# A change to a kernel

A Trainium2 kernel in raw Bass. Each change is traced through the code before it is run; then its result is given, and at the end why.

## The inputs

The reference program's inputs, by name, type and shape:

~~~text
L0_attn_x: float32 [32, 256, 128]
L0_attn_Wq: float32 [128, 128]
L0_attn_bq: float32 [128]
L0_attn_Wk: float32 [128, 128]
L0_attn_bk: float32 [128]
L0_attn_Wv: float32 [128, 128]
L0_attn_bv: float32 [128]
L0_attn_Wo: float32 [128, 128]
L0_attn_bo: float32 [128]
L0_attn_prior_lambda: float32 []
L0_ffn_gate_w: float32 [12, 128]
L0_ffn_expert_bias: float32 [12]
L0_ffn_w1: float32 [8, 256, 128]
L0_ffn_w2: float32 [8, 128, 256]
~~~

## The kernel

This version passes the check below. Parts that the changes do not touch are left out, as marked.

~~~python
from contextlib import ExitStack
import concourse.bass as bass
from concourse import mybir
F32 = mybir.dt.float32
F32R = mybir.dt.float32r
BF16 = mybir.dt.bfloat16
I32 = mybir.dt.int32
ALU = mybir.AluOpType
ACT = mybir.ActivationFunctionType
AX = mybir.AxisListType
P = 128
def wait(eng, sem, value):
    if not (isinstance(value, int) and value <= 0):
        eng.wait_ge(sem, value)
# ... lines 15 to 21 left out
def build(nc, x, wq, bq, wk, bk, wv, bv, wo, bo, lam, gate, ebias, w1, w2, ident, tri, prior, out, reach):
    N, D = x.shape
    E = gate.shape[1]
    FE = w1.shape[1] // 256
    L = prior.shape[0]
# ... lines 27 to 35 left out
    DENSE = (1, 7)
# ... lines 37 to 40 left out
    TS = max(n for _, n in SEG)
    GS = 256
# ... lines 43 to 64 left out
    ROUTED = [q for q in range(NSEG) if q not in DENSE]
# ... lines 66 to 68 left out
    chunks = [(n + 3) // 4 for n in tiles]
# ... lines 70 to 74 left out
    _, DE = counted(DENSE, [n // 2 for n in tiles])
    LB, _ = counted(DENSE, chunks)
    K0 = through(chunks)
    KB, KE = counted(ROUTED, chunks)
    H0 = through((n + 7) // 8 for n in tiles)
    OFF = [tiles[0] if q == 1 else 0 for q in range(NSEG)]
    def chunk(q, k):
        return 4 * k, min(4 * k + 4, tiles[q])
# ... lines 83 to 88 left out
    def added(b, step, q, t0, t1, each=1):
        for i, t in enumerate(range(t0, t1)):
# ... lines 91 to 103 left out
    def plan(nxt):
        if not nxt:
            return {}
        nk = chunks[nxt]
# ... lines 108 to 126 stand in the diff
    ROOM = {q: (CAP[q], NTH[q] % 2) for q in ROUTED}
    xg_all = {(n, i): nc.dram_tensor(f"xg{n}_{i}", (n * GS, 2 * D), BF16).ap() for n, i in sorted(set(ROOM.values()))}
    yg_all = {(n, i): nc.dram_tensor(f"yg{n}_{i}", (n * GS + 16, D), F32).ap() for n, i in sorted(set(ROOM.values()))}
    kq_kept = nc.dram_tensor("kq_kept", (P, 4, L), BF16).ap()
    PARTS = {room: {ROOM[3]: 2, ROOM[4]: 5}.get(room, 1) for room in ROOM.values()}
    xg = {q: xg_all[ROOM[q]] for q in ROUTED}
    yg = {q: yg_all[ROOM[q]] for q in ROUTED}
    with ExitStack() as ctx:
        def sb(name, shape, dt=F32):
            return ctx.enter_context(nc.sbuf_tensor(name, shape, dt))
        def sem(name):
            return ctx.enter_context(nc.semaphore(name))
        x_all = sb("x_all", [P, TILES * D])
        big = sb("big", [P, 2 * YB * D])
        w1_f = big[:, 0:FE * 256].rearrange("p (e f) -> p e f", f=256)
        y_back = big[:].rearrange("p (t c d) -> p t c d", c=2, d=D)
# ... lines 143 to 148 stand in the diff
        tri_f = sb("tri_f", [P, P])
        tri_h = sb("tri_h", [P, P], BF16)
        ones_h = sb("ones_h", [P, P], BF16)
        zeros = sb("zeros", [P, 2 * D], BF16)
        rank = sb("rank", [P, E])
        first_slot = sb("first_slot", [P, NG])
        neg_half = sb("neg_half", [P, TS])
        stats = sb("stats", [P, TS, 6])
# ... lines 157 to 161 left out
        xt_f = sb("xt_f", [P, 2, 4 * P])
        logits = sb("logits", [P, TS, E])
        masked = sb("masked", [P, TS, E])
        eq = sb("eq", [P, TS, E])
        ranked = sb("ranked", [P, TS, E])
# ... lines 167 to 170 left out
        hot0 = sb("hot0", [P, TS, E])
        hot1 = sb("hot1", [P, TS, E])
        chosen = sb("chosen", [P, E, TS + 1], BF16)
        earlier = sb("earlier", [P, E, TS + 1], BF16)
        go_on = sb("go_on", [P, E, TS + 1], BF16)
# ... lines 176 to 178 left out
        ND = max(tiles[q] for q in DENSE)
        mix = sb("mix", [P, ND, E])
# ... lines 181 to 194 left out
        base = sb("base", [P, E])
# ... lines 196 to 227 left out
        a_xt_hi = sb("a_xt_hi", [P, L], BF16)
        a_xt_lo = sb("a_xt_lo", [P, L], BF16)
        kq_hi = sb("kq_hi", [P, 2, L], BF16)
        kq_lo = sb("kq_lo", [P, 2, L], BF16)
        k_op = sb("k_op", [P, 2, G, L], BF16)
        q_in = sb("q_in", [P, 2, G, L], BF16)
        q_op = sb("q_op", [P, G, L], BF16)
# ... lines 235 to 237 left out
        ot_sb = sb("ot_sb", [P, 2, L])
        rden = sb("rden", [P, KT, H])
        o_n = sb("o_n", [P, KT, D])
        o_t = sb("o_t", [P, L])
        bias_parts = sb("bias_parts", [P, 3, D], BF16)
        three_rows = sb("three_rows", [P, P], BF16)
        banks = ctx.enter_context(nc.psum_tensor("banks", [P, 8, 512], F32))
        x_in = [sem(f"x_in{s}") for s in range(HALF)]
        consts_in, w1_in, w2_in, gate_in, attn_in = (
            sem("consts_in"), sem("w1_in"), sem("w2_in"), sem("gate_in"), sem("attn_in"))
        zero_in = {k: sem(f"zero_in{k[0]}_{k[1]}") for k in xg_all}
        out_stored = sem("out_stored")
        pool_set, dve_set, pool_split, ffn_ready, tri_ready, attn_ready, attn_pool_ready = (
            sem("pool_set"), sem("dve_set"), sem("pool_split"), sem("ffn_ready"), sem("tri_ready"), sem("attn_ready"),
# ... lines 252 to 261 stand in the diff
            "up_done h_ready down_done y_ready").split()}
        scattered = [sem(f"scattered{i}") for i in range(2)]
        cols_in = [sem(f"cols_in{i}") for i in range(RX // 2)]
        y_out = [sem(f"y_out{i}") for i in range(RY // 2)]
        gathered = [sem(f"gathered{t}") for t in range(YB)]
        kq_in = [sem(f"kq_in{i}") for i in range(2)]
        kq_out = sem("kq_out")
        combined, dense_added = sem("combined"), sem("dense_added")
        A = {n: sem(f"a_{n}") for n in (
            "stats_done var_ready rstd_ready rstd_step norm_step xn_ready xn_turned xt_hi_ready xt_ready "
# ... lines 272 to 274 left out
            "on_turned o_ready2 proj_done x_added").split()}
# ... lines 276 to 278 left out
        def tile_cols(t, n=1):
            return x_all[:, bass.ds(t * D, n * D)]
        block = ctx.enter_context(nc.Block())
        @block.sync
        def _(sp):
# ... lines 284 to 288 left out
            def clear(n, i, part=0):
# ... lines 290 to 292 left out
                rows = xg_all[n, i].rearrange("(n p) c -> p n c", p=P)
                k = 2 * n // PARTS[n, i]
                sp.dma_start(rows[:, part * k:part * k + k, :], bc(zeros[:], 1, k)).then_inc(zero_in[n, i], 16)
            load_x(0)
            sp.dma_start(ident_f[:], ident).then_inc(consts_in, 16)
            sp.dma_start(tri_f[:], tri).then_inc(consts_in, 16)
            sp.dma_start(gate_t[:], gate).then_inc(gate_in, 16)
            sp.dma_start(ebias_b[:], ebias.broadcast_to([P, E])).then_inc(gate_in, 16)
# ... lines 301 to 314 left out
            for r in range(3):
                sp.dma_start(band[32 * r:32 * r + 32, :],
                             prior[L // 2 - 32:L // 2, L // 2 - 32 - reach:L // 2 + reach]).then_inc(attn_in, 16)
            clear(*ROOM[2])
            def load_cols(q, g):
# ... lines 320 to 323 left out
                if pair >= RX // 2:
                    sp.wait_ge(C["up_done"], LAST[pair - RX // 2])
                sp.dma_start_transpose(x_cols[:, pair % (RX // 2), :, 0:both * GS],
                                       xg[q][g * GS:(g + both) * GS, :]).then_inc(cols_in[pair % (RX // 2)], 16)
            def store_y(q, g):
# ... lines 329 to 333 left out
                wait(sp, C["y_ready"], GB[q] + g + both)
                rows = yg[q][g * GS:(g + both) * GS, :]
# ... lines 336 to 359 left out
            def keep_rows(b):
# ... lines 361 to 363 left out
                for part, rows in enumerate((kq_hi, kq_lo)):
                    sp.dma_start(kq_kept[:, 2 * part:2 * part + 2, :], rows[:]).then_inc(kq_out, 16)
# ... lines 366 to 402 left out
        U, Y, GR, GD, TF = (0, 1), (2, 3), 4, 5, 7
        ST, MX, PV, M = (0, 1), (2, 3, 4), 5, (6, 7)
# ... lines 405 to 407 left out
        def ranks_of():
            return banks[:, RB, 0:E * (TS + 1)].rearrange("p (e t) -> p e t", e=E)
        @block.tensor
        def _(pe):
            def turn_tokens(q, k):
                m = K0[q] + k
                wait(pe, R["xn_ready"], m + 1)
                wait(pe, R["xtf_ready"], m)
                t0, t1 = chunk(q, k)
# ... lines 417 to 434 stand in the diff
                if q == 0:
                    pe.wait_ge(tri_ready, 1)
                pe.matmul(banks[:, RB, 0:E * (TS + 1)], ones_h[:], earlier[:].rearrange("p e t -> p (e t)"),
                          start=True, stop=False, skip_group_check=True)
                pe.matmul(ranks_of()[:, :, 0:nt], tri_h[:], chosen[:, :, 1:nt + 1],
                          start=False, stop=True, skip_group_check=True).then_inc(R["ranked_done"], 1)
            def route(q):
# ... lines 442 to 451 stand in the diff
                count_ranks(q)
                if q == 0:
                    pe.wait_ge(ffn_ready, 1)
# ... lines 455 to 461 left out
            def up(q, g, e):
# ... lines 463 to 465 left out
                wait(pe, C["h_ready"], n - 1)
                hi, lo = (x_cols[:, m // 2 % (RX // 2), part, bass.ts(m % 2, GS)] for part in range(2))
                first_layer(n, hi, lo, e)
            def first_layer(n, hi, lo, e):
                for c in range(2):
                    o = banks[:, U[n % 2], bass.ts(c, GS)]
                    w_hi = w_all[:, bass.ds(e + c * P, P)]
                    w_lo = w_all[:, bass.ds(e + 256 + c * P, P)]
                    pe.matmul(o, w_hi, hi, start=True, stop=False)
                    pe.matmul(o, w_hi, lo, start=False, stop=False)
                    mm = pe.matmul(o, w_lo, hi, start=False, stop=True)
                mm.then_inc(C["up_done"], 1)
            def dense_up(q, g):
# ... lines 479 to 481 left out
                wait(pe, C["h_ready"], n - 1)
                first_layer(n, xd_hi[:, bass.ts(g // FE, GS)], xd_lo[:, bass.ts(g // FE, GS)], g % FE * WE)
            def dense_down(q, g):
                down(q, g, g % FE * WE)
            def dense_experts(q, begun=0, nxt=None):
                for g in range(groups[q] + 2):
                    if begun <= g < groups[q]:
                        dense_up(q, g)
# ... lines 490 to 499 stand in the diff
                n = GB[q] + g
                wait(pe, C["h_ready"], n + 1)
                m = g + (EB[q] if q not in DENSE else EE[6] if q == 7 else 0)
                if g % 2 == 0:
                    wait(pe, C["y_ready"], n - 2 if g else n - 1)
                for c in range(2):
                    w = w_all[:, bass.ds(e + 512 + 2 * c * P, 2 * P)].bitcast(F32)
                    for j in range(2):
                        o = banks[:, Y[m // 2 % 2], bass.ts(2 * (m % 2) + j, P)]
                        mm = pe.matmul(o, h_f[:, n % 4, bass.ds(c * GS + j * P, P)], w, start=c == 0 and j == 0,
                                       stop=c == 1, skip_group_check=True)
                mm.then_inc(C["down_done"], 1)
# ... lines 512 to 514 left out
            def experts(q, nxt=None, b=None, held=None):
                ng = groups[q]
                at = plan(nxt)
                begun = 0 if held is None else 2
                held = held or first_owners(q)
                for g in range(ng + 2):
# ... lines 521 to 525 left out
                        held.update(zip(range(g + 1, g + 9), load_owners(q, g + 1)))
                    if 2 <= g < ng + 2:
                        down(q, g - 2, held.pop(g - 2))
                    for what, i in at.get(g, ()):
# ... lines 530 to 535 stand in the diff
                    if q == 0 and g == 1:
                        turn_tokens_of(0)
                    if q == 0 and g == 3:
                        count_ranks(2)
# ... lines 540 to 543 left out
                    if q == 0 and g == 11:
                        pe.wait_ge(R["xtf_ready"], K0[3])
# ... lines 546 to 555 left out
            def banks_back(q, nxt=None):
                pe.wait_ge(C["h_ready"], GE[q])
                pe.wait_ge(C["y_ready"], GE[q])
                if nxt:
                    pe.wait_ge(R["xtf_ready"], K0[nxt + 1])
                    pe.wait_ge(R["ranks_read"], NTH[nxt] + 1)
            pe.wait_ge(zeros_ready, 1)
# ... lines 563 to 569 stand in the diff
                wait(pe, A["x_added"], b - 3)
                for t in range(KT):
                    mm = pe.transpose(banks[:, MB(b), bass.ts(t, P)], a_xn[:, t, :], ident_f[:])
                mm.then_inc(A["xn_turned"], 1)
            def project(b):
                wait(pe, A["xt_ready"], b + 1)
                for which, w_hi, w_lo in ((0, wq_hi, wq_lo), (1, wk_hi, wk_lo)):
                    o = banks[:, MB(b), bass.ts(which, L)]
# ... lines 578 to 581 left out
                    mm = pe.matmul(o, w_lo[:], a_xt_hi[:], start=False, stop=True)
                mm.then_inc(A["kq_done"], 1)
            def values(b):
                wait(pe, A["xt_ready"], b + 1)
                wait(pe, A["shift_ready"], 2 * b - 1)
                for t in range(KT):
                    o = banks[:, M[1], bass.ts(t, P)]
                    pe.matmul(o, a_xt_hi[:, bass.ts(t, P)], wv_hi[:], start=True, stop=False)
                    pe.matmul(o, a_xt_hi[:, bass.ts(t, P)], wv_lo[:], start=False, stop=False)
                    mm = pe.matmul(o, a_xt_lo[:, bass.ts(t, P)], wv_hi[:], start=False, stop=True)
                mm.then_inc(A["v_done"], 1)
            def raw_half(rb, par, v, k):
                gp, qt, j = raw_tile(v)
                r, g = 32 * j, 2 * gp + k
                return pe.matmul(banks[:, MX[(16 * rb + v) % 3], bass.ts(k, L)],
                                 q_in[r:r + 32, par, g, bass.ts(qt, P)], k_op[r:r + 32, par, g, :],
                                 start=k == 0, stop=True, skip_group_check=True)
            def score_half(b, par, u, k):
                gp, kt, j = u // 8, u % 8 // 4, u % 4
                r, g = 32 * j, 2 * gp + k
                return pe.matmul(banks[:, ST[u % 2], bass.ts(k, L)], k_op[r:r + 32, par, g, bass.ts(kt, P)],
# ... lines 603 to 625 left out
            def prior_to_scores(b, u0):
                for u in (u0, u0 + 1):
                    for r in range(4):
                        mm = add_band(ST[u % 2], u % 8 // 4, r)
                    mm.then_inc(A["st_done"], 1)
            def prior_to_raws(rb, v0):
                for v in (v0, v0 + 1):
                    for r in range(4):
                        mm = add_band(MX[(16 * rb + v) % 3], raw_tile(v)[1], r)
                    mm.then_inc(A["raw_done"], 1)
            def weighted(b, par, w):
# ... lines 637 to 643 left out
                for j in range(J):
                    v = v_op[:, par, kt, J * k + j].rearrange("p s c -> p (s c)")[:, bass.ds(16 * gp, 32)]
                    mm = pe.matmul(banks[32 * j:32 * j + 32, PV, bass.ts(k, L)], v,
                                   probs[:, w // 2 % 2, j, bass.ts(k, L)],
                                   start=w == 0, stop=gp == 1 and kt == 1, skip_group_check=True)
                mm.then_inc(A["pv_done"], 1)
            def turn_cols(b, par, gp):
                wait(pe, A["cols_ready"], 2 * b + gp + 1)
                o = banks[:, M[1], :].bitcast(BF16)
                for k in range(2):
                    for qt in range(KT):
                        mm = pe.transpose(o[:, bass.ts(2 * k + qt, P)],
                                          max_cols[:, gp, k, qt].rearrange("p j c -> p (j c)"), ident_h[:])
                mm.then_inc(A["cols_turned"], 1)
            def turn(b, par, ahead=True, main=True, behind=True, then=None, held=None):
                nxt = 1 - par
                for s in range(8):
# ... lines 661 to 690 left out
                    if s == 4:
                        if main:
                            weighted(b, par, 2)
                        if behind:
# ... lines 695 to 697 left out
                            for qt in range(KT):
                                for k in range(2):
                                    mm = pe.transpose(banks[:, M[1], bass.ts(2 * qt + k, P)],
                                                      ot_sb[:, k, bass.ts(qt, P)], ident_f[:])
                            mm.then_inc(A["ot_turned"], 1)
                    if s == 5:
                        if main:
                            weighted(b, par, 3)
                        if behind:
                            wait(pe, A["o_ready"], b)
                            for t in range(KT):
                                mm = pe.transpose(banks[:, M[1], bass.ts(t, P)], o_n[:, t, :], ident_f[:])
                            mm.then_inc(A["on_turned"], 1)
                    if s == 6:
                        if main:
                            weighted(b, par, 4)
                        if behind:
# ... lines 715 to 717 left out
                            for t in range(KT):
                                o = banks[:, M[0], bass.ts(t, P)]
                                pe.matmul(o, three_rows[:], bias_parts[:, 2, :], start=True, stop=False)
                                mm = pe.matmul(o, o_t[:, bass.ts(t, P)], wstage[:, 3, :], start=False, stop=True)
                            mm.then_inc(A["proj_done"], 1)
# ... lines 723 to 738 left out
            turn(-1, 1, main=False, behind=False)
            turn(0, 0, behind=False)
            held = None
            for b in range(1, NBATCH):
# ... lines 743 to 746 left out
                then = PHASES.get(b + 1, (None,))[0]
                held = first_owners(then) if then else None
                turn(b, b % 2, ahead=b < NBATCH - 1, then=then, held=held)
            turn(NBATCH, 0, ahead=False, main=False)
            experts(6, 7)
            dense_experts(7)
        @block.scalar
        def _(act):
# ... lines 755 to 761 stand in the diff
                t0, t1 = chunk(q, k)
                turned = banks[:, TF, 0:(t1 - t0) * P]
                if q not in DENSE:
                    act.activation(xt_f[:, m % 2, 0:(t1 - t0) * P], turned, ACT.Copy).then_inc(R["xtf_ready"], 1)
                    return
                if q == 7:
# ... lines 768 to 773 stand in the diff
                nt = SEG[q][1]
                act.activation(tanh_gap[:, 0:nt], gap[:, 0:nt], ACT.Tanh, scale=0.5).then_inc(R["tanh_ready"], 1)
# ... lines 776 to 783 stand in the diff
                xt = tile_cols(SEG[q][0] + t)
                act.activation(xt, xt, ACT.Identity, bias=z_bias[:, q % 2, t:t + 1],
                               scale=z_scale[:, q % 2, t:t + 1]).then_inc(R["zero_added"], 1)
            def by_parity(ap, slots=False):
                return ap.rearrange("p (c s j) -> p c j s" if slots else "p (c j s) -> p c j s", c=2, j=2)
            def silu(q, g):
                n = GB[q] + g
                wait(act, C["up_done"], n + 1)
                wait(act, C["down_done"], n - 3)
                u, f = banks[:, U[n % 2], :], h_f[:, n % 4, :]
                if q not in DENSE:
                    u, f = by_parity(u, True), by_parity(f)
                act.activation(f, u, ACT.Silu).then_inc(C["h_ready"], 1)
            def dense_experts(q, zero=(), nxt=None):
                for g in range(groups[q] + 2):
# ... lines 799 to 802 left out
                    if g == 2 and q == 1:
                        for t in range(tiles[1]):
                            add_zero_expert(1, t)
# ... lines 806 to 814 stand in the diff
                if g % 2 == 0 and g + 1 < groups[q]:
                    return
                both = g % 2 + 1
                wait(act, C["down_done"], n + 1)
                wait(act, y_out[m // 2 % (RY // 2)], 16 * (m // RY))
                first = m - g % 2
                act.activation(y_rows[:, first % RY:first % RY + both].rearrange("p a j d -> p (a j d)"),
                               banks[:, Y[m // 2 % 2], 0:both * GS], ACT.Copy).then_inc(C["y_ready"], both)
            def experts(q, nxt=None, zero=()):
                ng = groups[q]
                at = plan(nxt)
                for g in range(ng + 2):
# ... lines 827 to 830 left out
                            add_zero_expert(*i)
                    if 2 <= g < ng + 2:
                        take_y(q, g - 2)
# ... lines 834 to 839 stand in the diff
                        token_cols_of(0)
                    if q == 0 and g == 2:
                        weigh(2)
# ... lines 843 to 849 left out
            def high_weights():
                act.wait_ge(w1_in, 16)
                act.activation(wv4[:, :, 0:256], w1_f, ACT.Copy).then_inc(high_ready, 1)
            high_weights()
            route(0)
            def token_cols_of(b):
                wait(act, A["xn_turned"], b + 1)
                wait(act, A["v_done"], b)
                act.activation(a_xt_hi[:], banks[:, MB(b), 0:L], ACT.Copy).then_inc(A["xt_hi_ready"], 1)
            def high_part(b):
                wait(act, A["kq_done"], b + 1)
                wait(act, kq_out, 32 * b)
                act.activation(kq_hi[:].rearrange("p w c -> p (w c)"), banks[:, MB(b), :],
                               ACT.Copy).then_inc(A["kq_hi_ready"], 1)
            def turn(b, par, ahead=True, main=True, behind=True, zero=None):
                for s in range(8):
                    if s == 2 and behind:
                        wait(act, A["pv_done"], 8 * b)
                        wait(act, A["ot_turned"], b - 1)
                        act.activation(ot_sb[:].rearrange("p k c -> p (k c)"),
                                       banks[:, PV, :], ACT.Copy).then_inc(A["ot_ready"], 1)
                    for u in (2 * s, 2 * s + 1):
                        if main:
# ... lines 873 to 875 left out
                            act.activation(probs[:, four % 2, u % 4, :], banks[:, ST[u % 2], :],
                                           ACT.Exp).then_inc(A["exp_done"], 1)
                    if zero:
                        q, t0, t1 = zero
                        for t in range(t0 + s * (t1 - t0) // 8, t0 + (s + 1) * (t1 - t0) // 8):
# ... lines 881 to 885 left out
                    if s == 5 and behind:
                        wait(act, A["on_turned"], b)
                        wait(act, A["proj_done"], b - 1)
                        act.activation(o_t[:], banks[:, M[1], 0:L], ACT.Copy).then_inc(A["o_ready2"], 1)
            dense_experts(1, [(0, t) for t in range(tiles[0])], 2)
            experts(0)
            turn(-1, 1, main=False, behind=False, zero=ZERO[-1])
            turn(0, 0, behind=False)
            for b in range(1, NBATCH):
                if b in PHASES:
                    experts(*PHASES[b])
                turn(b, b % 2, ahead=b < NBATCH - 1, zero=ZERO.get(b))
            turn(NBATCH, 0, ahead=False, main=False)
            experts(6, 7, [(7, t) for t in range(tiles[7])])
            dense_experts(7)
# ... lines 901 to 906 stand in the diff
            pool.memset(base[:], FAR)
            pool.memset(ones_h[:], 1.0)
            pool.memset(chosen[:], 0.0)
# ... lines 910 to 912 left out
            pool.iota(rank[:], pattern=[[-1, E]], base=E, channel_multiplier=0,
# ... lines 914 to 916 left out
            pool.memset(go_on[:, :, 0:1], 0.0)
            pool.memset(q_in[:], 0.0).then_inc(pool_set, 1)
            pool.memset(max_cols[:], 0.0)
# ... lines 920 to 925 stand in the diff
                pool.tensor_scalar(var_eps[:, half], meanvar[:, half, 1], EPS, 1.0, ALU.add,
                                   ALU.mult).then_inc(R["eps_added"], 1)
                pool.wait_ge(R["eps_added"], H0[q] + h + 1)
                pool.tensor_tensor(rstd[:, half], var_eps[:, half], neg_half[:, half],
                                   ALU.pow).then_inc(R["rstd_done"], 1)
            def token_root_all(q):
                nh = (SEG[q][1] + 7) // 8
                pool.wait_ge(R["aggr_done"], H0[q] + nh)
                whole = slice(OFF[q], OFF[q] + SEG[q][1])
                pool.tensor_scalar(var_eps[:, whole], meanvar[:, whole, 1], EPS, 1.0, ALU.add,
                                   ALU.mult).then_inc(R["eps_added"], nh)
                pool.wait_ge(R["eps_added"], H0[q] + nh)
                pool.tensor_tensor(rstd[:, whole], var_eps[:, whole], neg_half[:, whole],
                                   ALU.pow).then_inc(R["rstd_done"], nh)
# ... lines 940 to 945 left out
            def scatter_rows(q, t0, t1, paced=None):
                if t0 == 0:
                    if q != 2:
                        pool.wait_ge(R["split_done"], KE[q])
# ... lines 950 to 952 left out
                    wait(pool, C["up_done"], GE[used[-1]] if used else 0)
                for t in range(t0, t1):
                    if q == 2 and t % 4 == 0:
                        pool.wait_ge(R["split_done"], KB[q] + t // 4 + 1)
                    for c in range(2):
                        pace(paced, c)
                        pool.indirect_dma_start(
                            xg[q], bass.IndirectOffsetOnAxis(slots[:, q % 4, c, t:t + 1], 0),
                            xs[:, NTH[q] % 2, t, :], None, bounds_check=CAP[q] * GS - 1,
                            oob_is_err=False).then_inc(scattered[NTH[q] % 2], 16)
            def gather_rows(q, t0, t1, paced=None):
# ... lines 964 to 966 left out
                wait(pool, combined, TB[q] + t1 - YB)
                for t in range(t0, t1):
                    for c in range(2):
                        pace(paced, c)
                        i = (TB[q] + t) % YB
                        pool.indirect_dma_start(
                            y_back[:, i, c, :], None, yg[q],
                            bass.IndirectOffsetOnAxis(slots[:, q % 4, c, t:t + 1], 0)).then_inc(gathered[i], 16)
            def attention_constants():
                n = [0]
                def done(ins):
                    n[0] += 1
                    ins.then_inc(pool_split, 1)
                    pool.wait_ge(pool_split, n[0])
                def split(hi, lo, src):
                    done(pool.tensor_copy(hi, src))
                    return pool.tensor_tensor(lo, src, hi, ALU.subtract)
                pool.wait_ge(attn_in, 192)
                done(pool.tensor_scalar(wq_s[:], wstage[:, 0, :], QSCALE, 1.0, ALU.mult, ALU.mult))
                split(wq_hi[:], wq_lo[:], wq_s[:])
                split(wk_hi[:], wk_lo[:], wstage[:, 1, :])
                split(wv_hi[:], wv_lo[:], wstage[:, 2, :]).then_inc(attn_pool_ready, 1)
            def root(S, b, n, ve, rs, mv):
# ... lines 990 to 993 left out
                wait(pool, S["xn_ready"], b)
                pool.tensor_tensor(rs[:], ve[:], neg_half[:, 0:n], ALU.pow).then_inc(S["rstd_ready"], 1)
            def norm_apply(S, b, tile0, n, mv, rs, dst):
                wait(pool, S["var_ready"], b + 1)
                wait(pool, S["xn_turned"], b)
# ... lines 999 to 1002 left out
                pool.tensor_tensor(dst[:], dst[:], bc(rs[:], 2, D), ALU.mult).then_inc(S["xn_ready"], 1)
            def batch_norm(b):
                if b >= KT + 1:
                    pool.wait_ge(A["cols_ready"], 2 * (b - 2) + 1)
                root(A, b, KT, a_var_eps, a_rstd, a_meanvar)
                norm_apply(A, b, KT * b, KT, a_meanvar, a_rstd, a_xn)
            def spread(rows, q, t0, t1, b, steps, first=0):
                n = 2 * (t1 - t0)
                normed = b + (first > 5)
                for t in range(t0, t1):
                    at = [first + (2 * (t - t0) + c) * steps // n for c in range(2)]
                    if normed * 8 + 6 <= b * 8 + at[0] and normed + 3 < NBATCH:
                        batch_norm(normed + 3)
                        normed += 1
                    same = at[0] == at[1]
                    counts = [16 * b + 2 * at[0] + (1 if same else 2), 16 * b + 2 * at[1] + 2]
                    rows(q, t, t + 1, (A["st_done"], *counts))
                if normed * 8 + 6 <= b * 8 + first + steps and normed + 3 < NBATCH:
                    batch_norm(normed + 3)
            def beside_block(rows, q, t0, t1, block, done="y_ready", root=None, over=None):
                n = 2 * (t1 - t0)
                g0, ng = over or (1, groups[block])
                halves = list(range((SEG[root][1] + 7) // 8)) if root else []
                for i, t in enumerate(range(t0, t1)):
                    after = [g0 + (2 * i + c) * ng // n for c in range(2)]
                    while halves and after[1] > 2 * halves[0]:
                        token_root(root, halves.pop(0))
                    rows(q, t, t + 1, (C[done], GB[block] + after[0], GB[block] + after[1]))
            def norm_turns(b0, b1):
                for b in range(b0, b1):
# ... lines 1033 to 1042 stand in the diff
            gather_rows(0, 0, 4)
            batch_norm(2)
            for b, t0, t1 in ((0, 10, 13), (1, 13, 17), (2, 17, 21)):
                spread(gather_rows, 0, 4 + 2 * b, 6 + 2 * b, b, 4)
                spread(scatter_rows, 2, t0, t1, b, 4, 4)
            spread(scatter_rows, 2, 21, 24, 3, 4)
            norm_turns(3, 4)
            gather_rows(0, 10, 12)
            token_roots(3)
            t0 = 0
            for b in range(4, 15):
                t1 = t0 + (3 if b in (6, 10) else 2)
                spread(gather_rows, 2, 2 * b - 8, 2 * b - 6, b, 4)
                spread(scatter_rows, 3, t0, t1, b, 4, 4)
                t0 = t1
            spread(gather_rows, 2, 22, 24, 15, 4)
# ... lines 1059 to 1061 left out
            for b in range(16, 24):
                t1 = t0 + 4 - b % 2
                spread(gather_rows, 3, 2 * b - 32, 2 * b - 30, b, 4)
                spread(scatter_rows, 4, t0, t1, b, 4, 4)
# ... lines 1066 to 1081 stand in the diff
            for t in range(2, tiles[5]):
                gather_rows(5, t, t + 1)
            for t in range(tiles[6]):
                gather_rows(6, t, t + 1)
        @block.vector
        def _(dve):
            def norm_stats(S, b, tile0, n, st, mv):
                q = next(i for i in range(HALF) if SEG[i][0] <= tile0 < SEG[i][0] + tiles[i])
                if q in DENSE:
# ... lines 1091 to 1093 left out
                wait(dve, S["stats_done"], b)
                for t in range(n):
                    i = dve.bn_stats(st[:, t, :], tile_cols(tile0 + t))
                i.then_inc(S["stats_done"], 1)
            def norm_moments(S, b, n, st, mv):
                wait(dve, S["stats_done"], b + 1)
                wait(dve, S["xn_ready"], b)
# ... lines 1101 to 1109 left out
            def token_stats(q, k):
# ... lines 1111 to 1115 left out
                for t in range(*chunk(q, k)):
                    i = dve.bn_stats(stats[:, OFF[q] + t, :], tile_cols(t0 + t))
                i.then_inc(R["stats_done"], 1)
            def token_moments(q, h):
                dve.wait_ge(R["stats_done"], min(K0[q] + 2 * h + 2, K0[q + 1]))
                wait(dve, R["xn_ready"], 0 if q == 1 else K0[q])
                for t in range(OFF[q] + 8 * h, OFF[q] + min(8 * h + 8, SEG[q][1])):
                    i = dve.bn_aggr(meanvar[:, t, :], stats[:, t, :])
                i.then_inc(R["aggr_done"], 1)
            def token_rows(q, k):
                dve.wait_ge(R["rstd_done"], H0[q] + k // 2 + 1)
                wait(dve, R["xn_turned"], 0 if q == 1 else K0[q] + max(0, k + 1 - XB // 4))
                for t in range(*chunk(q, k)):
                    o = OFF[q] + t
                    i = dve.tensor_scalar(xn[:, o % XB, :], tile_cols(SEG[q][0] + t), meanvar[:, o, 0:1],
                                          rstd[:, o:o + 1], ALU.subtract, ALU.mult)
                i.then_inc(R["xn_ready"], 1)
            def token_split(q, k):
                if NTH[q] >= 2:
                    dve.wait_ge(scattered[NTH[q] % 2], landed(ROUTED[NTH[q] - 2]))
                dve.wait_ge(R["xn_ready"], K0[q] + k + 1)
                t0, t1 = chunk(q, k)
                four, r0 = slice(t0, t1), (OFF[q] + t0) % XB
                dve.tensor_copy(xs[:, NTH[q] % 2, four, 0:D], xn[:, r0:r0 + t1 - t0, :]).then_inc(R["hi_done"], 1)
                dve.wait_ge(R["hi_done"], KB[q] + k + 1)
                dve.tensor_tensor(xs[:, NTH[q] % 2, four, D:2 * D], xn[:, r0:r0 + t1 - t0, :], xs[:, NTH[q] % 2, four, 0:D],
                                  ALU.subtract).then_inc(R["split_done"], 1)
# ... lines 1143 to 1145 left out
            def best_expert(q):
                nt = SEG[q][1]
                dve.wait_ge(R["gate_done"], K0[q + 1])
# ... lines 1149 to 1256 left out
            def dense_low(q, k):
                t0, t1 = chunk(q, k)
                m = K0[q] + k
                dve.wait_ge(R["xtf_ready"], m + 1)
                dve.tensor_tensor(xd_lo[:, t0 * P:t1 * P], xt_f[:, m % 2, 0:(t1 - t0) * P], xd_hi[:, t0 * P:t1 * P],
                                  ALU.subtract).then_inc(R["low_ready"], 1)
            def mixture(q):
# ... lines 1264 to 1267 left out
                dve.wait_ge(R["mix_ready"], DENSE.index(q) + 1)
            def dense_sums(q, g):
                n = GB[q] + g
                dve.wait_ge(C["down_done"], n + 2)
                dve.wait_ge(R["zero_added"], ZE[q])
                wait(dve, C["y_ready"], n)
                m = g + (EE[6] if q == 7 else 0)
                for i in range(2):
                    for j in range(2):
                        t = g // FE * 2 + j
                        xt = tile_cols(SEG[q][0] + t)
                        y = dve.scalar_tensor_tensor(xt, banks[:, Y[m // 2 % 2], bass.ts(2 * i + j, P)],
                                                     mix[:, t, (g + i) % FE:(g + i) % FE + 1], xt, ALU.mult, ALU.add)
                        if i == 0 and j == 1:
                            link(y)
                y.then_inc(C["y_ready"], 2)
                if g % FE == FE - 2:
                    dve.wait_ge(C["y_ready"], n + 2)
                    alone(dve, dense_added)
# ... lines 1287 to 1304 left out
            def experts(q, nxt=None):
                ng = groups[q]
                at = plan(nxt)
# ... lines 1308 to 1379 left out
            def batch_stats(b):
                norm_stats(A, b, KT * b, KT, a_stats, a_meanvar)
            def batch_moments(b):
                norm_moments(A, b, KT, a_stats, a_meanvar)
# ... lines 1384 to 1413 left out
            def token_low(b):
                wait(dve, A["xt_hi_ready"], b + 1)
                dve.tensor_tensor(a_xt_lo[:], banks[:, MB(b), 0:L], a_xt_hi[:], ALU.subtract).then_inc(A["xt_ready"], 1)
# ... lines 1417 to 1420 left out
            def turn(b, par, ahead=True, main=True, behind=True):
                nxt = 1 - par
                for s in range(8):
# ... lines 1424 to 1443 left out
                    if s == 4 and behind:
                        wait(dve, A["ot_turned"], b)
                        wait(dve, A["on_turned"], b - 1)
                        ov = banks[:, M[1], :].rearrange("p (q h c) -> p q h c", q=KT, c=16)
# ... lines 1448 to 1451 left out
                    if s == 5 and 3 <= b + 3 < NBATCH:
                        batch_stats(b + 3)
                    if s == 0 and b == 0:
                        combine(0, 0)
                        combine(0, 1)
                        batch_stats(2)
                        batch_moments(2)
                    if s == 6 and ahead:
                        columns(b + 1, 0)
                    if s == 7 and behind:
# ... lines 1462 to 1464 left out
                        dve.tensor_tensor(xt, banks[:, M[0], 0:KT * D], xt,
                                          ALU.add).then_inc(A["x_added"], 1)
                    for q, t in ADDS.get((b, s), ()):
# ... lines 1468 to 1474 left out
            dve.wait_ge(gate_in, 32)
            dve.wait_ge(pool_set, 2)
            dve.tensor_copy(ident_h[:], ident_f[:])
# ... lines 1478 to 1486 left out
            dense_sums(1, 0)
            halves_of(2, 0)
            dense_sums(1, 2)
            halves_of(2, 1)
            halves_of(2, 2)
            dense_sums(1, 4)
            token_rows(2, 0)
            token_rows(2, 1)
            dense_sums(1, 6)
            batch_stats(0)
            batch_moments(0)
            token_rows(2, 2)
            token_rows(2, 3)
            dense_sums(1, 8)
            token_split(2, 0)
            token_split(2, 1)
            dve.wait_ge(R["split_done"], KB[2] + 2)
            token_rows(2, 4)
            token_rows(2, 5)
            dense_sums(1, 10)
            token_split(2, 2)
            token_split(2, 3)
            first_choice(2)
            dense_sums(1, 12)
            second_choice(2)
            dense_sums(1, 14)
            batch_stats(1)
            batch_moments(1)
# ... lines 1515 to 1527 left out
            turn(-1, 1, main=False, behind=False)
            turn(0, 0, behind=False)
            for b in range(1, NBATCH):
                if b in PHASES:
                    experts(*PHASES[b])
                turn(b, b % 2, ahead=b < NBATCH - 1)
            turn(NBATCH, 0, ahead=False, main=False)
# ... lines 1535 to 1538 left out
def kernel(**inputs):
# ... lines 1540 to 1545 left out
    B, L, D = x.shape
# ... lines 1547 to 1552 left out
    pos = np.arange(L, dtype=np.float32)
# ... lines 1554 to 1581 left out
~~~

## The check

Each version is built for the chip and then run in the instruction-level simulator with its race detector on. The run must end, and the outputs must be finite and agree with the reference within bounds. A version can fail by a data race, a semaphore race, a deadlock, NaN or inf, wrong values, a read of memory that it has not written, or a refusal by the build. The simulator fills memory that was never written with NaN and refuses most reads of bytes that still belong to an earlier tile.

## Change 1, to the kernel above

~~~diff
--- before.py
+++ after.py
@@ -108,19 +108,21 @@
         at = {"stats": range(nk), "moments": [min(2 * h + 1, nk - 1) for h in range((nk + 1) // 2)],
               "rows": [3 + 2 * k for k in range(nk)], "split": [4 + 2 * k for k in range(nk)],
               "turn": [6 + 2 * k for k in range(nk)], "gate": [7 + 2 * k for k in range(nk)],
+              "logits": [8 + 2 * k for k in range(nk)],
               "first": (2 * nk + 6, 2 * nk + 7), "second": (2 * nk + 8, 2 * nk + 9),
               "ranks": (2 * nk + 11,), "weigh": (2 * nk + 11,), "weights": (2 * nk + 11,), "bases": (2 * nk + 12,),
               "slots": (2 * nk + 13, 2 * nk + 14)}
         if nxt in DENSE:
-            at = {"stats": (0, 0), "moments": (0,), "rows": (3, 4), "turn": (5, 6), "gate": (6, 7), "low": (7, 8),
+            at = {"stats": (0, 0), "moments": (0,), "rows": (3, 4), "turn": (5, 6), "logits": (7, 8), "gate": (6, 7), "low": (7, 8),
                   "first": (8,), "second": (9,), "weigh": (10,), "weights": (11,), "mix": (12,)}
         plans = {}
         for what, groups_at in at.items():
             for i, g in enumerate(groups_at):
                 plans.setdefault(g, []).append((what, i))
         return plans
-    COLS = {9: (0, 1), 10: (2, 3), 12: (4, 5)}
-    GATES = {10: (0, 1), 11: (2, 3), 13: (4, 5)}
+    BESIDE = {9: (("T0",), ("T1",)), 10: (("C0", "T2"), ("L0", "C1", "T3")),
+              11: (("L1", "C2", "T4"), ("L2", "C3", "T5")), 12: (("L3", "C4"), ("L4", "C5")), 13: (("L5",), ())}
+    COPIES = {9: "T0 T1", 10: "C0 T2 C1 T3", 11: "C2 T4 C3 T5", 12: "C4 C5"}
     def landed(q):
         return sum(32 * tiles[i] for i in ROUTED[NTH[q] % 2:NTH[q] + 1:2])
     assert D == P and FE * 256 == w1.shape[1] and KT == 2 and G * J == H and E == 12 and FE == 8
@@ -143,6 +145,8 @@
         probs = sb("probs", [P, 2, J, 2 * L])
         w_all = sb("w_all", [P, FE * WE], BF16)
         gate_t = sb("gate_t", [P, E])
+        gate_p = sb("gate_p", [P, 32])
+        lines = sb("lines", [P, 2, P])
         ebias_b = sb("ebias_b", [P, E])
         ident_f = sb("ident_f", [P, P])
         ident_h = sb("ident_h", [P, P], BF16)
@@ -252,10 +256,11 @@
             sem("attn_pool_ready"))
         high_ready = sem("high_ready")
         zeros_ready = sem("zeros_ready")
+        gate_ready = sem("gate_ready")
         bias_ready = sem("bias_ready")
         waits_met = sem("waits_met")
         R = {n: sem(f"r_{n}") for n in (
-            "stats_done aggr_done eps_added rstd_done xn_ready xn_turned xtf_ready gate_done hi_done split_done "
+            "stats_done aggr_done eps_added rstd_done xn_ready xn_turned xtf_ready lines_done lines_ready gate_done hi_done split_done "
             "step gap_ready tanh_ready weights_ready chosen_ready ranked_done ranks_read "
             "owners_ready slots_ready zero_ready zero_added low_ready mix_ready").split()}
         C = {n: sem(f"c_{n}") for n in (
@@ -417,18 +422,28 @@
                 for t in range(t1 - t0):
                     mm = pe.transpose(banks[:, TF, bass.ts(t, P)], xn[:, (OFF[q] + t0 + t) % XB, :], ident_f[:])
                 mm.then_inc(R["xn_turned"], 1)
-            def gate_logits(q, k):
+            def gate_lines(q, k):
                 m = K0[q] + k
                 wait(pe, R["xtf_ready"], m + 1)
                 if k == 0 and q not in DENSE:
                     wait(pe, R["ranks_read"], NTH[q])
+                if k:
+                    wait(pe, R["lines_ready"], m)
                 if q == 7:
                     pe.wait_ge(A["ot_ready"], NBATCH)
                 t0, t1 = chunk(q, k)
                 for t in range(t1 - t0):
-                    mm = pe.matmul(banks[:, GD if q in DENSE else GR, bass.ts(t0 + t, E)], xt_f[:, m % 2, bass.ts(t, P)], gate_t[:],
-                                   start=True, stop=True)
-                mm.then_inc(R["gate_done"], 1)
+                    mm = pe.matmul(banks[32 * t:32 * t + 32, GD if q in DENSE else GR, 3 * P:4 * P], gate_p[:],
+                                   xt_f[:, m % 2, bass.ts(t, P)], start=True, stop=True)
+                mm.then_inc(R["lines_done"], 1)
+            def gate_logits(q, k):
+                m = K0[q] + k
+                wait(pe, R["lines_ready"], m + 1)
+                t0, t1 = chunk(q, k)
+                n = t1 - t0
+                picked = ident_f[0:32 * n, 0:32 * n].rearrange("p (t e) -> p t e", e=32)[:, :, 0:E]
+                pe.matmul(banks[:, GD if q in DENSE else GR, t0 * E:t1 * E].rearrange("p (t e) -> p t e", e=E),
+                          lines[0:32 * n, m % 2, :], picked, start=True, stop=True).then_inc(R["gate_done"], 1)
             def count_ranks(q):
                 nt = SEG[q][1]
                 wait(pe, R["chosen_ready"], NTH[q] + 1)
@@ -442,10 +457,16 @@
                 nk = chunks[q]
                 for k in range(nk):
                     turn_tokens(q, k)
+                    if k >= 2:
+                        gate_logits(q, k - 2)
                     if k >= 1:
-                        gate_logits(q, k - 1)
+                        gate_lines(q, k - 1)
                 if q == 0:
                     turn_tokens(1, 0)
+                gate_logits(q, nk - 2)
+                gate_lines(q, nk - 1)
+                if q == 0:
+                    gate_lines(1, 0)
                 gate_logits(q, nk - 1)
                 if q == 0:
                     gate_logits(1, 0)
@@ -490,10 +511,14 @@
                     if q == 1 and g == 2:
                         pe.wait_ge(w2_in, 16)
                     for half in range(2):
-                        if nxt and g in GATES:
-                            gate_logits(nxt, GATES[g][half])
-                        if nxt and g in COLS:
-                            turn_tokens(nxt, COLS[g][half])
+                        for what in BESIDE.get(g, ((), ()))[half] if nxt else ():
+                            k = int(what[1])
+                            if what[0] == "T":
+                                turn_tokens(nxt, k)
+                            if what[0] == "C":
+                                gate_lines(nxt, k)
+                            if what[0] == "L":
+                                gate_logits(nxt, k)
                         if g >= 2 and half == 0:
                             dense_down(q, g - 2)
             def down(q, g, e):
@@ -530,6 +555,8 @@
                         if what == "turn":
                             turn_tokens(nxt, i)
                         if what == "gate":
+                            gate_lines(nxt, i)
+                        if what == "logits":
                             gate_logits(nxt, i)
                         if what == "ranks":
                             count_ranks(nxt)
@@ -563,7 +590,7 @@
             for _ in range(80):
                 pe.matmul(banks[:, U[0], 0:2 * D], zeros[:, 0:P], zeros[:], start=True, stop=True)
             pe.wait_ge(consts_in, 32)
-            pe.wait_ge(gate_in, 32)
+            pe.wait_ge(gate_ready, 1)
             def turn_tokens_of(b):
                 wait(pe, A["xn_ready"], b + 1)
                 wait(pe, A["kq_ready"], b)
@@ -755,7 +782,7 @@
             def token_cols(q, k):
                 m = K0[q] + k
                 wait(act, R["xn_turned"], m + 1)
-                wait(act, R["gate_done"], m - 1)
+                wait(act, R["lines_done"], m - 1)
                 read = [d for d in DENSE if K0[d] <= m - 2 < K0[d + 1]]
                 if read:
                     act.wait_ge(R["low_ready"], LB[read[0]] + m - 1 - K0[read[0]])
@@ -768,6 +795,13 @@
                     act.wait_ge(C["up_done"], GE[1])
                 act.activation(xt_f[:, m % 2, 0:(t1 - t0) * P], turned, ACT.Copy)
                 act.activation(xd_hi[:, t0 * P:t1 * P], turned, ACT.Copy).then_inc(R["xtf_ready"], 1)
+            def token_lines(q, k):
+                m = K0[q] + k
+                wait(act, R["lines_done"], m + 1)
+                wait(act, R["gate_done"], m - 1)
+                n = 32 * (chunk(q, k)[1] - chunk(q, k)[0])
+                act.activation(lines[0:n, m % 2, :], banks[0:n, GD if q in DENSE else GR, 3 * P:4 * P],
+                               ACT.Copy).then_inc(R["lines_ready"], 1)
             def weigh(q):
                 wait(act, R["gap_ready"], q + 1)
                 wait(act, R["weights_ready"], q)
@@ -776,8 +810,13 @@
             def route(q):
                 for k in range(chunks[q]):
                     token_cols(q, k)
+                    if k >= 1:
+                        token_lines(q, k - 1)
                 if q == 0:
                     token_cols(1, 0)
+                token_lines(q, chunks[q] - 1)
+                if q == 0:
+                    token_lines(1, 0)
                 weigh(q)
             def add_zero_expert(q, t):
                 wait(act, R["zero_ready"], q + 1)
@@ -806,9 +845,11 @@
                     if g >= 3:
                         for i in zero[2 * g - 6:2 * g - 4]:
                             add_zero_expert(*i)
-                    if nxt:
-                        for k in COLS.get(g, ()):
-                            token_cols(nxt, k)
+                    for what in COPIES.get(g, "").split() if nxt else ():
+                        if what[0] == "T":
+                            token_cols(nxt, int(what[1]))
+                        if what[0] == "C":
+                            token_lines(nxt, int(what[1]))
             def take_y(q, g):
                 n = GB[q] + g
                 m = EB[q] + g
@@ -834,6 +875,8 @@
                     for what, i in at.get(g, ()):
                         if what == "turn":
                             token_cols(nxt, i)
+                        if what == "gate":
+                            token_lines(nxt, i)
                         if what == "weigh":
                             weigh(nxt)
                     if q == 0 and g == 1:
@@ -901,6 +944,7 @@
         @block.gpsimd
         def _(pool):
             pool.memset(zeros[:], 0.0).then_inc(zeros_ready, 1)
+            pool.memset(gate_p[:], 0.0)
             pool.memset(scan0[:], 0.0)
             pool.memset(scan1[:], 0.0)
             pool.memset(scan2[:], 0.0)
@@ -920,6 +964,8 @@
             pool.memset(v_op[:], 0.0).then_inc(pool_set, 1)
             pool.wait_ge(pool_set, 3)
             pool.memset(v_op[:, :, :, :, 0:3:2, HD:HD + 1], 1.0)
+            pool.wait_ge(gate_in, 32)
+            pool.tensor_copy(gate_p[:, 0:E], gate_t[:]).then_inc(gate_ready, 1)
             def token_root(q, h):
                 pool.wait_ge(R["aggr_done"], H0[q] + h + 1)
                 half = slice(OFF[q] + 8 * h, OFF[q] + min(8 * h + 8, SEG[q][1]))
@@ -1033,10 +1079,10 @@
                     batch_norm(b + 3)
             token_roots(0)
             token_roots(1)
-            attention_constants()
             scatter_rows(0, 0, 7)
             token_root_all(2)
             scatter_rows(0, 7, 12)
+            attention_constants()
             batch_norm(0)
             batch_norm(1)
             scatter_rows(2, 0, 10)
@@ -1066,16 +1112,19 @@
                 t0 = t1
             spread(gather_rows, 3, 16, 18, 24, 4)
             norm_turns(24, 25)
-            beside_block(gather_rows, 3, 18, 24, 4, root=5)
-            spread(scatter_rows, 5, 0, 5, 25, 8)
-            for b in range(26, 29):
-                spread(gather_rows, 4, b - 26, b - 25, b, 2)
-                spread(scatter_rows, 5, 5 * b - 125, 5 * b - 120, b, 6, 2)
-            spread(gather_rows, 4, 3, 8, 29, 8)
-            beside_block(gather_rows, 4, 8, 24, 5, root=6, over=(1, 22))
+            beside_block(gather_rows, 3, 18, 24, 4, root=5, over=(1, 24))
+            beside_block(scatter_rows, 5, 0, 5, 4, over=(26, 9))
+            spread(scatter_rows, 5, 5, 9, 25, 6)
+            spread(gather_rows, 4, 0, 1, 25, 2, 6)
+            for b in range(26, 28):
+                spread(gather_rows, 4, 2 * b - 51, 2 * b - 49, b, 3)
+                spread(scatter_rows, 5, 4 * b - 95, 4 * b - 91, b, 5, 3)
+            spread(gather_rows, 4, 5, 8, 28, 5)
+            spread(scatter_rows, 5, 17, 20, 28, 3, 5)
+            spread(gather_rows, 4, 8, 13, 29, 8)
+            beside_block(gather_rows, 4, 13, 28, 5, root=6, over=(1, 22))
             beside_block(scatter_rows, 6, 0, 2, 5, over=(23, 4))
             spread(scatter_rows, 6, 2, 10, 30, 8)
-            spread(gather_rows, 4, 24, 28, 31, 8)
             for t in range(2):
                 gather_rows(5, t, t + 1)
             token_roots(7)
~~~

### Trace

1. Inventory, in diff order.
- `plan`: new "logits" entries. `COLS`/`GATES` become `BESIDE` (PE) and `COPIES` (ACT).
- New SBUF `gate_p` [P,32] and `lines` [P,2,P], about 1.1 KiB per partition. New semaphores `gate_ready`, `lines_done`, `lines_ready`.
- PE: `gate_lines` writes columns 384 to 511 of bank GR=4 or GD=5, one quadrant per tile. `gate_logits` multiplies `lines` by a strided view of `ident_f`.
- PE `route`, `dense_experts`, `experts`: new order of turn (T), lines (C) and logits (L). The start-up wait is now `gate_ready`.
- ACT: `token_cols` waits `lines_done`. New `token_lines` copies PSUM to `lines`. `route`, `dense_experts` and `experts` call it.
- Pool: zeroes `gate_p`, copies the gate in, moves `attention_constants`, re-paces late gathers and scatters. The DVE block has no hunk.

2. New operands. `gate_p` is zeroed on Pool, then columns 0 to 11 are copied. Both instructions give each Q7 core its own partitions, and `pool.wait_ge(pool_set, 3)` lies between them. PE waits `gate_ready` 1, raised by the copy. A 32-column stationary writes partitions 32t to 32t+31, a legal column tile. For a full chunk `gate_logits` contracts over 32·4=128 rows; a two-tile chunk reads `lines[0:64]`, and 64 rows of `ident_f` match it. `token_lines` writes exactly those rows first.

3. Can ACT reading lines in bank 4 meet a PE write to bank 4? `gate_lines` with k>0 waits `lines_ready` m, and `gate_logits` waits `lines_ready` m+1. Each PE write to the bank after lines k therefore follows ACT's copy of k. `start=True` clears bits over the whole bank per quadrant, but each of these groups is a single matmul, so no partial sum is lost. Logits columns end at 28·12=336 for a 28-tile segment, below 384.

4. `route(0)`, three chunks. PE runs T0; T1, C0; T2, L0, C1; T(1,0); L1, C2, C(1,0), L2, L(1,0). ACT runs cols0; cols1, lines0; cols2, lines1; cols(1,0); lines2; lines(1,0). cols2 waits `lines_done` 1, from C0, which needs only xtf 1. lines2 waits `gate_done` 1, from L0. lines(1,0) waits `gate_done` 2, from L1, issued before C2. Every wait points backwards, so this part ends.

5. Next, `dense_experts(1, ..., 2)`. The PE body per g is: for each half, run `BESIDE.get(g, ...)[half]`, and only afterwards `if g >= 2 and half == 0: dense_down(q, g - 2)`.
- g=9: T0; down(7); T1.
- g=10: C0, T2; down(8); L0, C1, T3.
- g=11: L1, C2, T4; down(9); L2, C3, T5.
- g=12: L3, C4; down(10); L4, C5.
- g=13: L5; down(11).
Before the change, `COLS` placed T4 and T5 at g=12, after down(9) had been issued at g=11.

6. ACT against that order: g=10 copies C0, T2, C1, T3 and g=11 copies C2, T4, C3, T5. With K0[2]=3+1=4, cols for T2 (m=6) waits `lines_done` 5, from C0. lines for C3 (m=7) waits `gate_done` 6, from L1. ACT and PE do not block each other on these semaphores.

7. T4 also needs DVE. `turn_tokens(2, 4)` has `wait(pe, R["xn_ready"], m + 1)`, m=8, so 9. Segments 0 and 1 give 4 increments and chunks 0 to 3 of segment 2 give four more, making 8. The ninth is `token_rows(2, 4)`. Where does DVE issue it? The unchanged printed list reads: `dense_sums(1, 6)`, batch statistics, `token_rows(2, 2)`, `token_rows(2, 3)`, `dense_sums(1, 8)`, `token_split(2, 0)`, `token_split(2, 1)`, a wait on `split_done`, then `token_rows(2, 4)`.

8. What does `dense_sums(1, 8)` need? `n = GB[q] + g` and `dve.wait_ge(C["down_done"], n + 2)`, so `down_done` must reach GB[1]+10. Each `down` adds 1 through `mm.then_inc(C["down_done"], 1)`, so ten downs, 0 to 9, must be done. After g=10, PE has issued down(0) to down(8): nine. down(9) is issued at g=11, half 0, behind T4 in the PE stream.

9. The loop closes. PE sits in T4's wait for `xn_ready` 9. DVE sits in `dense_sums(1, 8)` waiting for `down_done` GB[1]+10, in front of `token_rows(2, 4)` in its own stream. A wait on an engine's stream holds what follows it, and TensorE's only pull-ahead is LDWEIGHTS; the Trainium skill's TensorE page says that matmuls start and complete in program order, so down(9) cannot overtake.

10. Could anything else free it? T4's other wait, `xtf_ready` 8, is met by cols3. `xn_ready` in R is raised in the printed code only by `token_rows`, and raising it elsewhere for chunk 4 would duplicate this printed call. `down_done` comes only from PE, which is stopped. Are T2 and T3 caught the same way? `token_rows(2, 2)` and `(2, 3)` follow `dense_sums(1, 6)`, which needs down(7), issued at g=9; T2 is at g=10, so those pass. L1 and C2 before T4 need only ACT copies. Only T4 is one down too early.

11. Remaining places. The `plan` order gives, for routed segments, C at 7+2k and L at 8+2k, with "first" at 2nk+6, the same g as the last L. In the dense plan "logits" stands before "gate", so at g=7 L0 precedes C1, and `token_lines(7,0)` was issued at g=6. Both orders are consistent. `lines` double-buffers through `gate_done` m-1. `attention_constants` moved behind the scatters still precedes both `batch_norm` calls. The late Pool pacing covers gather tiles of segment 4 as 0, 1 to 4, 5 to 7, 8 to 12, 13 to 27 and scatter tiles of segment 5 as 0 to 4, 5 to 8, 9 to 16, 17 to 19, with no gap. Its `over` thresholds come long after the stop, and some waits behind them are left out.

12. Weighing. The cycle in steps 7 to 9 depends on no timing: the PE and DVE orders are both fixed and each waits for an instruction queued behind the other's wait. It occurs in the first dense phase, with no earlier fault found in the printed lines. The PE call with `nxt=2` is in left-out lines, but ACT's call passes 2 and its copies depend on PE's turns. The forecast is that the run stops with PE at T4 and DVE at `dense_sums(1, 8)`.

Verdict before the run: it deadlocks (chance of passing: 4 in 100).

### Result

The version deadlocked.

~~~text
DeadlockException: Deadlock detected!
simulate(): machine quiescent with 5 timeline(s) still parked — deadlock:
  Core 0: DVE waits for PE, PE waits for DVE.
  Core 0: DVE is stuck at I-27259 (EventSemaphore, just before kernel.py:1328): c_down_done (Sem153) is 9 and must be >= 10. PE I-1208 (Matmult, kernel.py:534) would add 1, but comes 8 instructions after I-1199, where PE is stuck; 190 more instructions would add to it.
  Core 0: PE is stuck at I-1199 (EventSemaphore, just before kernel.py:423): r_xn_ready (Sem130) is 8 and must be >= 9. DVE I-27279 (TensorScalarPtr, kernel.py:1179) would add 1, but comes 13 instructions after I-27259, where DVE is stuck; 24 more instructions would add to it.
  Core 0: PL is stuck at I-24648 (EventSemaphore, just before kernel.py:1038): a_var_ready (Sem185) is 1 and must be >= 2. DVE I-27359 (BNStatsAggregate, kernel.py:1152) would add 1, but comes 62 instructions after I-27259, where DVE is stuck; 30 more instructions would add to it.
  Core 0: SP is stuck at I-83 (DmaTransposeAnt, kernel.py:331): c_up_done (Sem151) is 12 and must be >= 18. PE I-1229 (Matmult, kernel.py:497) would add 1, but comes 25 instructions after I-1199, where PE is stuck; 187 more instructions would add to it.
  Core 0: ACT is stuck at I-21395 (EventSemaphore, just before kernel.py:792): r_xn_turned (Sem131) is 8 and must be >= 9. PE I-1203 (Matmult, kernel.py:423) would add 1, but comes 4 instructions after I-1199, where PE is stuck; 24 more instructions would add to it.
~~~

## Trying a fix

Steps 7 to 9 found this cycle: PE I-1199 is T4's wait, with `r_xn_ready` 8 of 9; DVE I-27259 is `dense_sums(1, 8)`, with `c_down_done` 9 of 10. T4 belongs behind down(9), therefore first in half 1 of g=11.

~~~diff
--- before.py
+++ after.py
@@ -122,5 +122,5 @@
         return plans
     BESIDE = {9: (("T0",), ("T1",)), 10: (("C0", "T2"), ("L0", "C1", "T3")),
-              11: (("L1", "C2", "T4"), ("L2", "C3", "T5")), 12: (("L3", "C4"), ("L4", "C5")), 13: (("L5",), ())}
+              11: (("L1", "C2"), ("T4", "L2", "C3", "T5")), 12: (("L3", "C4"), ("L4", "C5")), 13: (("L5",), ())}
     COPIES = {9: "T0 T1", 10: "C0 T2 C1 T3", 11: "C2 T4 C3 T5", 12: "C4 C5"}
     def landed(q):
~~~

down(9) is issued before T4, so `dense_sums(1, 8)` gets its tenth increment and DVE reaches `token_rows(2, 4)`. The order of T, L and C is unchanged, so `COPIES` still matches: ACT takes C2, T4, C3, T5. No memory or increment is added. The risk is a second fault hidden so far, most likely in the late Pool pacing of segments 4 and 5, whose `combined` waits meet left-out DVE additions. Chance of passing: 72 in 100.

The patched version passed the check.

The pass confirms that the placement of T4 was the fault and that the late Pool pacing, a risk in the forecast, holds in the simulator; the patched version was not run on a chip. The patch cures the cycle and gives up only T4's place ahead of down(9). C2 stays in half 0, and `COPIES` needs no edit. Another place to mend is the DVE stream: `token_rows(2, 4)` could move ahead of `dense_sums(1, 8)`, together with `token_split(2, 0)`, `token_split(2, 1)` and the wait on `split_done` that stand in front of it. The rows of `xn` are reused modulo `XB`, whose value is in left-out lines, and that wait keeps the new rows behind the splits that read the old ones.

## Why change 1 failed

The deciding rule is in the code: two in-order streams with crossed waits, each engine stopped in front of the instruction that would free the other. Before the change, `COLS` put T4 at g=12, behind down(9), and that order alone protected the same DVE stream. The TensorE page says matmuls start and complete in program order, so a chip would hang too (not run).

The trace in hindsight. Steps 7 to 9 decided it and hold. Step 12 rested on the unprinted PE call with `nxt=2`; the first result settles it, since PE stopped at that turn. The late Pool pacing of step 11 was not reached in the failing run. The patched version ran to its end with that pacing unchanged, so its left-out waits are met in the simulator.

To carry over. When a change moves work earlier in one engine's hand-ordered stream, find the other engine's instruction that raises its wait, and check that everything ahead of that instruction can finish using only what the first engine has already issued.
